# A change to a kernel

A Trainium2 kernel in raw Bass. Each change is traced through the code before it is run; then its result is given, and at the end why.

## The inputs

The reference program's inputs, by name, type and shape:

~~~text
x: float32 [8, 256, 256]
ctx_1024: float32 [8, 256, 256]
mask_BxS2_if1: int32 [8, 256]
mask_Bx1xS2_ik0: int32 [8, 1, 256]
g_xattn: float32 [4]
g_ffn: float32 [4]
L0_xattn_Wq: float32 [256, 256]
L0_xattn_Wk: float32 [256, 256]
L0_xattn_Wv: float32 [256, 256]
L0_xattn_Wcq: float32 [256, 256]
L0_xattn_Wck: float32 [256, 256]
L0_xattn_Wcv: float32 [256, 256]
L0_xattn_gamma: float32 [256]
L0_xattn_beta: float32 [256]
L0_xattn_W1: float32 [256, 256]
L0_xattn_b1: float32 [256]
L0_ffn_router_W: float32 [256, 15]
L0_ffn_router_b: float32 [15]
L0_ffn_sW1: float32 [256, 256]
L0_ffn_sb1: float32 [256]
L0_ffn_sW2: float32 [256, 256]
L0_ffn_sb2: float32 [256]
L0_ffn_eW1: float32 [15, 256, 256]
L0_ffn_eb1: float32 [15, 256]
L0_ffn_eW2: float32 [15, 256, 256]
L0_ffn_eb2: float32 [15, 256]
L1_xattn_Wq: float32 [256, 256]
L1_xattn_bq: float32 [256]
L1_xattn_Wk: float32 [256, 256]
L1_xattn_bk: float32 [256]
L1_xattn_Wv: float32 [256, 256]
L1_xattn_bv: float32 [256]
L1_xattn_Wo: float32 [256, 256]
L1_xattn_bo: float32 [256]
L1_ffn_gate_w: float32 [8, 256]
L1_ffn_expert_gate: float32 [8, 704, 256]
L1_ffn_expert_up: float32 [8, 704, 256]
L1_ffn_expert_down: float32 [8, 256, 704]
L1_ffn_shared_gate: float32 [704, 256]
L1_ffn_shared_up: float32 [704, 256]
L1_ffn_shared_down: float32 [256, 704]
L2_xattn_Wq: float32 [256, 256]
L2_xattn_bq: float32 [256]
L2_xattn_Wk: float32 [256, 256]
L2_xattn_bk: float32 [256]
L2_xattn_Wv: float32 [256, 256]
L2_xattn_bv: float32 [256]
L2_xattn_Wo: float32 [256, 256]
L2_xattn_bo: float32 [256]
L2_ffn_ln_gamma: float32 [256]
L2_ffn_ln_beta: float32 [256]
L2_ffn_Wr: float32 [8, 256]
L2_ffn_W12: float32 [8, 2048, 256]
L2_ffn_W3: float32 [8, 256, 1024]
L3_xattn_ln_gamma: float32 [256]
L3_xattn_ln_beta: float32 [256]
L3_xattn_w_q: float32 [256, 1024]
L3_xattn_w_kv: float32 [256, 2048]
L3_xattn_w_out: float32 [1024, 256]
L3_xattn_b_out: float32 [256]
L3_xattn_gate: float32 [1]
L3_ffn_shared_up: float32 [1, 256, 1024]
L3_ffn_shared_down: float32 [1, 1024, 256]
L3_ffn_routed_up: float32 [8, 256, 1024]
L3_ffn_routed_down: float32 [8, 1024, 256]
L3_ffn_router_w: float32 [256, 8]
~~~

## The kernel

This version passes the check below. Parts that the changes do not touch are left out, as marked.

~~~python
from contextlib import ExitStack
import numpy as np
import concourse.bass as bass
from concourse import mybir
from concourse.alu_op_type import AluOpType as ALU
F32 = mybir.dt.float32
F32R = mybir.dt.float32r
BF16 = mybir.dt.bfloat16
I32 = mybir.dt.int32
ACT = mybir.ActivationFunctionType
AX = mybir.AxisListType
P = 128
B = 8
S = 256
# ... lines 15 to 42 left out
    for _ in range(3):
# ... lines 44 to 80 left out
def moe_phase(nc, G, name, layer, E, K, FC, CG, R, NS, NRAW, EARLY, PER, glu, func, shared, w_dram, rw_dram, rb_dram=None,
# ... lines 82 to 94 left out
    RC = CW // NS
# ... lines 96 to 101 left out
    UE = NG * NS
# ... lines 103 to 107 left out
    assert FC % CG == 0 and CW % NS == 0 and ROWS <= XROWS and K * D * NGA <= R * WC
# ... lines 109 to 114 left out
    with ExitStack() as ctx:
# ... lines 116 to 207 left out
        for u in range(NE * UE):
            e, a = u // UE, u % UE * RC
            pieces.append((w_dram[e, u % UE // NS][:, u % NS * RC:(u % NS + 1) * RC], whi[:, e % R, a:a + RC], wlo[:, e % R, a:a + RC]))
# ... lines 211 to 222 left out
        with nc.Block() as block:
            @block.sync
            def _(sp):
# ... lines 226 to 233 left out
                if rb is not None:
                    sp.dma_start(rb[:, :], rb_dram.rearrange("(a d) -> a d", a=1).broadcast_to([P, E])).then_inc(loaded, 16)
# ... lines 236 to 249 left out
                if biases:
                    sp.dma_start(b1_sb[:, :, :].rearrange("p e f -> p (e f)"), w_bias[0].rearrange("(a e) f -> a (e f)", a=1).broadcast_to([P, NE * HC])).then_inc(bias_in, 16)
# ... lines 252 to 265 left out
                for u in range(U0, len(pieces)):
                    e, piece = divmod(u - NF, UE)
                    g = piece // NS
                    if piece % NS == 0 and R <= e < NE:
# ... lines 270 to 325 left out
            def _(pe):
# ... lines 327 to 333 left out
                def logits(t):
# ... lines 335 to 337 left out
                    for k in range(KC):
                        mm = pe.matmul(ltp[:, t, :], nT[t % 2][:, k, :], rw[:, k, :], start=(k == 0), stop=(k == KC - 1), skip_group_check=True)
                    mm.then_inc(lg_ready, 1)
                def ranks():
                    pe.wait_ge(mask_ready, 1)
                    for s in range(T - 1, 0, -1):
                        pe.matmul(rank[:, s:T, :], G["ones_bf"][:, :], Mb[:, 0:T - s, :], start=(s == T - 1), stop=False,
                                  skip_group_check=True)
                    pe.matmul(rank[:, :, :], G["before_bf"][:, :], Mb[:, :, :], start=False, stop=True, skip_group_check=True)
                    for t in range(T):
                        mm = pe.matmul(cntp, G["ones_bf"][:, :], Mb[:, t, :], start=(t == 0), stop=(t == T - 1), skip_group_check=True)
# ... lines 349 to 363 left out
                def up(i, e, s):
# ... lines 365 to 367 left out
                    pe.wait_ge(w_done, e * UE + (g + 1) * NS + NF)
# ... lines 369 to 640 left out
            def _(v):
                def bc_e(a):
                    return a[:, :].rearrange("p (t o) -> p t o", o=1).broadcast_to([P, T, E])
# ... lines 644 to 659 left out
                def route():
                    v.wait_ge(loaded, 16 * n_loads)
                    v.wait_ge(lg_ready, T)
                    if rb is not None:
                        v.tensor_tensor(lg[:, :, :], ltp[:, :, :], rb[:, :].rearrange("p (o e) -> p o e", o=1).broadcast_to([P, T, E]), ALU.add)
# ... lines 665 to 689 left out
                    iota = G["iota_e"][:, 0:E].rearrange("p (o e) -> p o e", o=1).broadcast_to([P, T, E])
# ... lines 691 to 746 left out
                    v.tensor_tensor(tE[:, :, :], cnt[:, :].rearrange("p (o e) -> p o e", o=1).broadcast_to([P, E, E]),
# ... lines 748 to 756 left out
                    v.tensor_tensor(lg[:, :, :], rank[:, :, :], offs[:, :].rearrange("p (o e) -> p o e", o=1).broadcast_to([P, T, E]), ALU.add)
# ... lines 758 to 784 left out
                    v.tensor_tensor(tB[:, :, :], ends[:, :].rearrange("p (o e) -> p o e", o=1).broadcast_to([P, NR, E]),
                                    G["iota_b"][:, 0:NR].rearrange("p (b o) -> p b o", o=1).broadcast_to([P, NR, E]), ALU.is_le)
# ... lines 787 to 792 left out
                    v.scalar_tensor_tensor(free_f[:, :, :], ends[:, :].rearrange("p (e o) -> p e o", o=1).broadcast_to([P, E, NG]), NG / BS,
                                           G["iota_e"][:, 0:NG].rearrange("p (o g) -> p o g", o=1).broadcast_to([P, E, NG]), ALU.mult, ALU.add)
# ... lines 795 to 920 left out
def constants():
# ... lines 922 to 926 left out
    return {
# ... lines 928 to 931 left out
        "below_e": np.broadcast_to((e[None, :] < e[:, None]).astype(np.float32), (P, 16, 16)).copy(),
        "iota_e": np.broadcast_to(e.astype(np.float32), (P, 16)).copy(),
        "iota_b": np.broadcast_to((BS * np.arange(64)).astype(np.float32), (P, 64)).copy(),
    }
def globals_of(nc, A):
    G = {
        "x": A.sb("x", [P, T, D]),
        "ident": A.sb("ident", [P, P]),
        "identr": A.sb("identr", [P, P], F32R),
# ... lines 941 to 963 left out
def moe_layer(nc, G, I, layer, jobs=(), first=(), ahead=None, narrow=None):
    if layer == 0:
        moe_phase(nc, G, "moe0", 0, E=15, K=3, FC=2, CG=2, R=8, NS=1, NRAW=3, glu=False, func=ACT.Relu, shared=True, w_dram=I["moe_w0"],
                  rw_dram=I["L0_ffn_router_W"].rearrange("(k p) e -> p k e", p=P), rb_dram=I["L0_ffn_router_b"],
                  w_bias=(I["moe_b1"], I["moe_b2"]), jobs=jobs, EARLY=3, PER=0, first=first, narrow=narrow)
    if layer == 1:
        moe_phase(nc, G, "moe1", 1, E=8, K=2, FC=6, CG=2, R=3, NS=2, NRAW=3, glu=True, func=ACT.Silu, shared=True, w_dram=I["moe_w1"],
                  rw_dram=I["rw1"].rearrange("(k p) e -> p k e", p=P), renorm=True, eps_sum=1e-20, jobs=jobs, EARLY=1, PER=2, first=first, narrow=narrow)
    if layer == 2:
        moe_phase(nc, G, "moe2", 2, E=8, K=2, FC=8, CG=2, R=2, NS=2, NRAW=2, glu=True, func=ACT.Silu, shared=False, w_dram=I["moe_w2"],
                  rw_dram=I["rw2"].rearrange("(k p) e -> p k e", p=P), eps_sum=1e-12, cap=640, clip=10000.0,
                  inner_norm=I["moe_ln"], jobs=jobs, EARLY=1, PER=0, first=first, ahead=ahead)
    if layer == 3:
        moe_phase(nc, G, "moe3", 3, E=8, K=2, FC=8, CG=4, R=3, NS=2, NRAW=4, glu=False, func=ACT.Gelu, shared=True, w_dram=I["moe_w3"],
                  rw_dram=I["L3_ffn_router_w"].rearrange("(k p) e -> p k e", p=P), add_input=True, EARLY=1, PER=3)
def pack_groups(ups, down, cg):
    e, _, f = ups[0].shape
# ... lines 981 to 1076 left out
def heads_phase(nc, G, I, name, layer, weights, w, inner, gate):
    H, dh = 16, 64
# ... lines 1079 to 1087 left out
    with ExitStack() as ctx:
# ... lines 1089 to 1114 left out
        o_ps = [ps(f"o{q}", [P, 512]) for q in range(2)]
# ... lines 1116 to 1137 left out
        def bc_t(a, n):
            return a.rearrange("p (o n) -> p o n", o=1).broadcast_to([P, TB, n])
        with nc.Block() as block:
            @block.sync
            def _(sp):
# ... lines 1143 to 1150 left out
                def row(dst, src, n):
                    sp.dma_start(dst, src.rearrange("(a d) -> a d", a=1).broadcast_to([P, n])).then_inc(rows_in, 16)
# ... lines 1153 to 1167 left out
            def _(pe):
# ... lines 1169 to 1189 left out
                def values(i, lo, s):
# ... lines 1191 to 1202 left out
                    for kc in range(KC):
                        mm = mm3(pe, o_ps[g % 2][:, 0:S], [a[:, kc, g, dh * e:dh * e + P] for a in V], [a[s % 4][:, kc, :] for a in pT],
                                 e == 0 and kc == 0, e == 1 and kc == KC - 1)
                    mm.then_inc(pv_done, 1)
                def project(i, lo, nxt):
                    wait(pe, ol_done, i, lo, NGR, (nxt + 1) * NGR)
                    out = o_ps[1][:, :].rearrange("p (t d) -> p t d", t=TB)
# ... lines 1210 to 1252 left out
            def _(act):
# ... lines 1254 to 1265 left out
                def o_hi(i, lo, turn, g):
# ... lines 1267 to 1269 left out
                    act.activation(OT[0][:, g, :], o_ps[g % 2][:, 0:S], ACT.Copy).then_inc(oh_done, 1)
# ... lines 1271 to 1283 left out
                for y in QT:
                    ins = act.activation(y[:, :, :], ident[:, 0:1].rearrange("p (a o) -> p a o", a=1).broadcast_to([P, H, S]), ACT.Copy, scale=0.0)
# ... lines 1286 to 1308 left out
            def _(v):
# ... lines 1310 to 1319 left out
                def o_lo(i, lo, turn, g):
                    wait(v, oh_done, i, lo, NGR, turn * NGR + g + 1)
                    v.tensor_tensor(OT[1][:, g, :], o_ps[g % 2][:, 0:S], OT[0][:, g, :].bitcast(F32), ALU.subtract).then_inc(ol_done, 1)
                def residual(i, lo, turn):
                    wait(v, out_ready, i, lo, 1, turn + 1)
                    out = o_ps[1][:, :].rearrange("p (t d) -> p t d", t=TB)
# ... lines 1326 to 1401 left out
            def _(pool):
                def normalize(i, lo, s):
                    wait(pool, r_done, i, lo, H, s + 1)
                    pool.tensor_tensor(p_sb[s % 4][:, :, :], p_sb[s % 4][:, :, :],
                                       ri[:, s % 4, :].rearrange("p (t o) -> p t o", o=1).broadcast_to([P, TB, S]), ALU.mult).then_inc(n_done, 1)
# ... lines 1407 to 1462 left out
def small_phase(nc, G, I, name, layer, weights, w, mask, biases, rotary):
    H, dh, L = 16, 16, 8
    NS = B * H
# ... lines 1466 to 1486 left out
    with ExitStack() as ctx:
# ... lines 1488 to 1490 left out
        x, ident, identr = G["x"], G["ident"], G["identr"]
# ... lines 1492 to 1520 left out
        o_ps = [ps(f"o{q}", [P, 512]) for q in range(2)]
# ... lines 1522 to 1532 left out
        def bc_t(a):
            return a.rearrange("p (o n) -> p o n", o=1).broadcast_to([P, TB, D])
        def both(bank):
            return bank[:, :].rearrange("p (c s) -> p c s", c=2)
        def rotate(e, b, kind, a1, a2):
            f = qf if kind == "q" else kf
            half = lambda y, i: y[:, :, :].rearrange("p t (h e d) -> p t h e d", e=2, d=8)[:, :, :, i, :]
            tab = lambda q, n: cs[:, :, q, :].rearrange("p t (o d) -> p t o d", o=1).broadcast_to([P, TB, n, 8])
# ... lines 1541 to 1552 left out
        with nc.Block() as block:
            @block.sync
            def _(sp):
# ... lines 1556 to 1563 left out
                def row(dst, src):
                    sp.dma_start(dst, src.rearrange("(a d) -> a d", a=1).broadcast_to([P, D])).then_inc(loaded, 16)
# ... lines 1566 to 1582 left out
            def _(pe):
                def scores(s):
# ... lines 1585 to 1594 left out
                    if rotary:
                        pe.matmul(bank[:, P:3 * P], ident16[:, :], tri[:, :, :], start=True, stop=False, skip_group_check=True)
                        pe.matmul(bank[:, 0:2 * P], q[:, h % 2, h // 2, 0:P], k[:, h // 2, :], start=False, stop=False, skip_group_check=True)
                        mm = pe.matmul(bank[:, 2 * P:3 * P], q[:, h % 2, h // 2, P:S], k[:, h // 2, 0:P], start=False, stop=True, skip_group_check=True)
                    else:
                        for t in range(TB):
                            mm = pe.matmul(bank[:, t * S:(t + 1) * S], q[:, h % 2, h // 2, t * P:(t + 1) * P], k[:, h // 2, :], start=(t == 0), stop=True,
                                           skip_group_check=True)
                    mm.then_inc(s_ready, 1)
                def shifted(s):
# ... lines 1605 to 1610 left out
                    if rotary:
                        if s == 0:
                            pe.wait_ge(dg_done, 1)
                        pe.matmul(bank[:, P:3 * P], tri[:, 0, :], dg[:, b, :, :], start=True, stop=False, skip_group_check=True)
                        pe.matmul(bank[:, 0:S], k[:, h // 2, 0:P], q[:, h % 2, h // 2, :], start=False, stop=False, skip_group_check=True)
                        mm = pe.matmul(bank[:, S:S + P], k[:, h // 2, P:S], q[:, h % 2, h // 2, 0:P], start=False, stop=True, skip_group_check=True)
                    else:
                        for c in range(KC):
                            mm = pe.matmul(bank[:, c * S:(c + 1) * S], k[:, h // 2, c * P:(c + 1) * P], q[:, h % 2, h // 2, :], start=(c == 0), stop=True,
                                           skip_group_check=True)
                    mm.then_inc(st_ready, 1)
                def values(s):
                    b, h = divmod(s, H)
                    g, half = h % 8, s // 8
                    if h == 0:
                        pe.wait_ge(v_ready, b + 1)
                    if g == 0 and half >= 2:
                        pe.wait_ge(on_done, half - 1)
                    out = o_ps[half % 2][:, 0:16 * (dh + 1)].rearrange("p (t h c) -> p t h c", t=2, h=8)
                    v = vp[b % 2]
                    if rotary and g == 0:
                        if s == 0:
                            pe.wait_ge(ind_done, 2)
                        pe.matmul(out[:, 1, :, :], ind[:, b, :], v[:, 1, 8 * (h // 8):8 * (h // 8) + 8, :], start=True, stop=False, skip_group_check=True)
                    pe.wait_ge(e_done, s + 1)
                    p = p_sb[s % 3]
                    if rotary:
                        blocks = [(0, 0, 0), (1, 0, P), (0, 1, 2 * P)]
                    else:
                        blocks = [(t, c, c * S + t * P) for c in range(KC) for t in range(TB)]
                    for i, (t, c, at) in enumerate(blocks):
                        mm = pe.matmul(out[:, t, g, :], p[:, at:at + P], v[:, c, h, :], start=(not rotary and g == 0 and i == 0),
                                       stop=(i == len(blocks) - 1), skip_group_check=True)
                    mm.then_inc(pv_done, 1)
                def project(bank, src, w_, swap=False):
                    for t in range(TB):
                        at = (1 - t if swap else t) * P
                        for k in range(KC):
                            mm = mm3(pe, bank[:, t * D:(t + 1) * D], [y[:, k, at:at + P] for y in src], [y[:, k, :] for y in w_],
                                     k == 0, k == KC - 1)
                    return mm
                def round_(kind, b, part):
                    pos = POS[(kind, b, part)]
                    bank = r_ps[pos % 2]
                    if pos >= 2:
                        before = ROUNDS[pos - 2][1:]
                        pe.wait_ge(rd_act if before[0] in ON_ACT else rd_dve, USED[before])
                    if kind == "nT":
                        pe.wait_ge(n_ready, b + 1)
                        for k in range(KC):
                            for t in range(TB):
                                mm = pe.transpose(bank[:, k * S + t * P:k * S + (t + 1) * P], n_sb[:, t, k * P:(k + 1) * P], ident[:, :])
                    elif kind == "q":
                        pe.wait_ge(rd_dve, done("nT", b))
                        mm = project(bank, nT, wq)
                    elif kind in ("qT", "kT"):
                        if part == 0:
                            pe.wait_ge(aux_done, b + 1)
                            pe.wait_ge(laid_lo, turn_of(b, kind[0]))
                        flat = (qs if kind == "qT" else ks)[:, :, :, :, :].rearrange("p t h g d -> p t (h g d)")
                        for c in range(2):
                            for t in range(TB):
                                at = c * S + (1 - t if kind == "qT" else t) * P
                                mm = pe.transpose(bank[:, at:at + P].bitcast(F32R), flat[:, t, (2 * part + c) * P:(2 * part + c + 1) * P], identr[:, :])
                    elif kind == "mt":
                        n = 4 * b + part
                        pe.wait_ge(mq_ready, n + 1)
                        mm = pe.transpose(bank[0:8, 0:P], mm_sb[n % 2][:, :, :, :].rearrange("p e a t -> p (e a t)"), ident[:, :])
                    elif kind == "OT":
                        pe.wait_ge(on_done, 2 * b + part + 1)
                        for t in range(TB):
                            mm = pe.transpose(bank[:, t * P:(t + 1) * P], o_sb[:, t, part * P:(part + 1) * P], ident[:, :])
                    else:
                        pe.wait_ge(rd_dve, done("OT", b, 1))
                        mm = project(bank, OT, wo, swap=True)
                    mm.then_inc(rd_ready, 1)
                for s in range(FIRST, max(LAST, NS + 2)):
                    if rotary and s == -26:
                        pe.wait_ge(masked, 1)
                        cnt = t_ps[0][:, 0:B * TB].rearrange("p (b t) -> p b t", t=TB)
                        pe.matmul(cnt, G["before_bf"][:, :], ok16[:, :, :], start=True, stop=False, skip_group_check=True)
                        pe.matmul(cnt[:, :, 1], G["ones_bf"][:, :], ok16[:, :, 0], start=False, stop=True, skip_group_check=True).then_inc(counted, 1)
                    if s == -8:
                        pe.wait_ge(cleared, 1)
                        if rotary:
                            pe.wait_ge(tri_ready, 1)
                    if rotary and s == -3:
                        pe.wait_ge(dg_done, 1)
                        for q in range(2):
                            pe.matmul(o_ps[q][:, :], G["ones_bf"][:, :], dgc[:, 4 * q:4 * q + 4, :], start=True, stop=True).then_inc(ind_ready, 1)
                    if 0 <= s + L < NS:
                        scores(s + L)
                    if 0 <= s < NS:
                        shifted(s)
                    for r in rounds_at(s):
# ... lines 1706 to 1711 stand in the diff
                    act.wait_ge(st_ready, s + 1)
                    if s >= 3:
                        act.wait_ge(pv_done, s - 2)
                    act.activation(p_sb[s % 3][:, :], t_ps[s % 2][:, 0:QB], ACT.Exp).then_inc(e_done, 1)
                def lay_hi(b, kind):
                    f, dst = (qf, qs) if kind == "q" else (kf, ks)
                    act.wait_ge(q_ready if kind == "q" else k_ready, b + 1)
                    if b > 0:
                        act.wait_ge(rd_ready, POS[(kind + "T", b - 1, 3)] + 1)
                    src = f[:, :, :].rearrange("p t (h d) -> p (t h) d", d=dh)
                    flat = dst[:, :, :, :, :].rearrange("p t h g d -> p (t h) g d")
                    src = src.rearrange("p n (o d) -> p n o d", o=1).broadcast_to([P, TB * H, 2, dh])
                    act.activation(flat[:, :, 0:2, :] if kind == "q" else flat[:, :, 0:3:2, :], src, ACT.Copy).then_inc(laid_hi, 1)
                def round_(kind, b, part):
                    pos = POS[(kind, b, part)]
                    bank = r_ps[pos % 2]
                    if kind == "nT":
                        act.wait_ge(rd_ready, pos + 1)
                        act.activation(nT[0][:, :, :], both(bank), ACT.Copy).then_inc(nT_hi, 1)
                    elif kind == "qT":
                        act.wait_ge(rd_ready, pos + 1)
                        if b >= 2:
                            act.wait_ge(st_ready, 16 * (b - 2) + 4 * part + 4)
                        for e in range(2):
                            ins = act.activation(QT[b % 2][64 * e:64 * e + 64, e, 2 * part:2 * part + 2, :], both(bank)[64 * e:64 * e + 64], ACT.Copy)
                        ins.then_inc(rd_act, 1)
                    elif kind == "mt":
                        n = 4 * b + part
                        act.wait_ge(rd_ready, pos + 1)
                        if n >= 2:
                            act.wait_ge(row_in, 32 * (n - 1))
                        act.activation(mT[n % 2][:, :], bank[0:8, 0:P], ACT.Copy, scale=-1.0)
                        act.drain().then_inc(mt_done, 1)
                        act.drain().then_inc(rd_act, 1)
                    elif kind == "OT":
                        act.wait_ge(rd_ready, pos + 1)
                        act.activation(OT[0][:, part, :], bank[:, 0:S], ACT.Copy).then_inc(OT_hi, 1)
                act.dma_start(mi[:, :], mask).then_inc(masks_in, 16)
                if rotary:
                    act.dma_start(cs[:, :, :, :], I["rotary"]).then_inc(tables_in, 16)
                    act.dma_start(tri_f[:, :], I["causal"][:, 0, 0:P]).then_inc(tables_in, 16)
                act.dma_start(bo[:, :], weights["bo"].rearrange("(a d) -> a d", a=1).broadcast_to([P, D])).then_inc(bo_in, 16)
                if rotary:
                    act.wait_ge(tables_in, 32)
                    act.activation(tri[:, :, :], tri_f[:, :].rearrange("p (o k) -> p o k", o=1).broadcast_to([P, 2, P]), ACT.Copy, scale=-1.0)
                    act.activation(ident16[:, :], ident[:, :], ACT.Copy)
                    act.drain().then_inc(tri_ready, 1)
                for s in range(FIRST, max(LAST, NS + 2)):
                    if 0 <= s < NS:
                        weights_of(s)
                    if rotary and s == -2:
                        for q in range(2):
                            act.wait_ge(ind_ready, q + 1)
                            act.activation(ind[:, 4 * q:4 * q + 4, :], o_ps[q][:, :].rearrange("p (b k) -> p b k", k=P), ACT.Copy).then_inc(ind_done, 1)
                    if s in LAY:
                        lay_hi(*LAY[s])
                    for r in rounds_at(s):
                        round_(*r)
            @block.vector
            def _(v):
                def largest(s):
                    b, h = divmod(s, H)
                    n, e, a = s // 4, h % 2, h % 4 // 2
                    v.wait_ge(s_ready, s + 1)
                    if h % 4 == (3 if rotary else 0) and n >= 2:
                        v.wait_ge(rd_ready, POS[("mt", (n - 2) // 4, (n - 2) % 4)] + 1)
                    m = m3 if rotary else mm_sb[n % 2]
                    v.tensor_reduce(m[:, e, a, :], s_ps[s % 2][:, 0:QB].rearrange("p (c k) -> p c k", c=MC), AX.X, ALU.max).then_inc(m_done, 1)
                    if h % 4 == 3:
                        if rotary:
                            v.drain()
                            v.tensor_tensor(mm_sb[n % 2][:, :, :, 0], m3[:, :, :, 0], m3[:, :, :, 1], ALU.max)
                            v.tensor_copy(mm_sb[n % 2][:, :, :, 1], m3[:, :, :, 2])
                        v.drain().then_inc(mq_ready, 1)
                def lay_lo(b, kind):
                    f, dst = (qf, qs) if kind == "q" else (kf, ks)
                    v.wait_ge(laid_hi, turn_of(b, kind))
                    src = f[:, :, :].rearrange("p t (h d) -> p (t h) d", d=dh)
                    flat = dst[:, :, :, :, :].rearrange("p t h g d -> p (t h) g d")
                    lo, hi = (2, 0) if kind == "q" else (1, 0)
                    v.tensor_tensor(flat[:, :, lo, :], src, flat[:, :, hi, :].bitcast(F32), ALU.subtract).then_inc(laid_lo, 1)
                def normalize(half):
# ... lines 1794 to 1797 left out
                    o = o_ps[half % 2][:, 0:16 * (dh + 1)].rearrange("p (n c) -> p n c", c=dh + 1)
# ... lines 1799 to 1801 left out
                    o4 = o_ps[half % 2][:, 0:16 * (dh + 1)].rearrange("p (t h c) -> p t h c", t=2, h=8)
                    r4 = ri[:, :].rearrange("p (t h o) -> p t h o", t=2, o=1).broadcast_to([P, 2, 8, dh])
# ... lines 1804 to 1852 left out
                for s in range(FIRST, max(LAST, NS + 2)):
                    if 0 <= s + L < NS:
# ... lines 1855 to 1873 left out
            def _(pool):
# ... lines 1875 to 1881 left out
                def aux(b):
                    if b > 0:
                        pool.wait_ge(rd_ready, POS[("kT", b - 1, 3)] + 1)
                    for t in range(TB):
                        cols = lambda y: y[:, TB * b + t:TB * b + t + 1].broadcast_to([P, H])
                        if rotary:
                            pool.tensor_copy(qs[:, t, :, 3, 0], kq[:, b, t:t + 1].broadcast_to([P, H]))
# ... lines 1889 to 1960 left out
def attention_layer(nc, G, I, layer, w=None):
# ... lines 1962 to 1971 left out
def single_phase(nc, G, I, name, weights, rows):
# ... lines 1973 to 1987 left out
    with ExitStack() as ctx:
# ... lines 1989 to 2012 left out
        before = sb("before", [P, P])
# ... lines 2014 to 2030 left out
        with nc.Block() as block:
            @block.sync
            def _(sp):
# ... lines 2034 to 2062 left out
                for r in range(0, XROWS, 512):
                    sp.dma_start(G["rows_x"][r:r + 512, :].rearrange("(p t) d -> p t d", p=P), zeros[:, :, :].broadcast_to([P, 4, D])).then_inc(zeroed, 16)
# ... lines 2065 to 2141 left out
            def _(act):
                def row(dst, src, n, done):
                    act.dma_start(dst, src.rearrange("(a n) -> a n", a=1).broadcast_to([P, n])).then_inc(done, 16)
# ... lines 2145 to 2154 left out
                act.activation(G["identr"][:, :], ident[:, :], ACT.Copy)
# ... lines 2156 to 2182 left out
            def _(v):
# ... lines 2184 to 2203 left out
                for _, k, name in ORDER:
# ... lines 2205 to 2223 left out
                    else:
# ... lines 2225 to 2265 left out
                        else:
                            v.tensor_tensor(a_sb[u][:, :, :], tiles, b1[:, :].rearrange("p (o d) -> p o d", o=1).broadcast_to([P, NT, D]),
# ... lines 2268 to 2311 left out
    I = {name[3:]: nc.dram_tensor(name, a.shape, mybir.dt.from_np(a.dtype), kind="ExternalInput").ap()
         for name, a in arrays.items()}
# ... lines 2314 to 2317 left out
~~~

## The check

Each version is built for the chip and then run in the instruction-level simulator with its race detector on. The run must end, and the outputs must be finite and agree with the reference within bounds. A version can fail by a data race, a semaphore race, a deadlock, NaN or inf, wrong values, a read of memory that it has not written, or a refusal by the build. The simulator fills memory that was never written with NaN and refuses most reads of bytes that still belong to an earlier tile.

## Change 1, to the kernel above

~~~diff
--- before.py
+++ after.py
@@ -1706,6 +1706,10 @@
                         round_(*r)
                     if 0 <= s - 1 < NS:
                         values(s - 1)
+                    if NS - H <= s < NS:
+                        wide = identr[:, 0:120].rearrange("p (o k) -> p o k", o=1).broadcast_to([P, 2, 120])
+                        for _ in range(2):
+                            pe.matmul(o_ps[(s - 1) // 8 % 2][:, 272:512], identr[:, :], wide, start=False, stop=True, skip_group_check=True)
             @block.scalar
             def _(act):
                 def weights_of(s):
~~~

### Trace

1. The single hunk adds, at the end of the PE loop body of `small_phase`, after `values(s - 1)`, two matmuls for each s with `NS - H <= s < NS`. They write PSUM `o_ps[(s - 1) // 8 % 2][:, 272:512]`, with `identr[:, :]` stationary and `wide` (a broadcast of `identr[:, 0:120]` to [128, 2, 120]) moving. The flags are `start=False, stop=True`. No wait or increment is added.

2. Range: `NS = B * H` = 128 and H = 16, so s runs from 112 to 127. The bank index is `(s - 1) // 8 % 2`:
- s = 112: 111 // 8 = 13, `o_ps[1]`.
- s = 113 to 120: half 14, `o_ps[0]`.
- s = 121 to 127: half 15, `o_ps[1]`.
This is always the bank that `values(s - 1)` has just written.

3. Shapes: the output has 240 fp32 columns, bytes 1088 to 2047 of one 2 KiB bank, and `wide` has 2 × 120 = 240 elements. Both operands are F32R in SBUF. `identr` is written in `single_phase` by `act.activation(G["identr"][:, :], ident[:, :], ACT.Copy)` and this phase's transposes already read it on PE. Whether the PE accepts a step-0 middle dim on a moving operand, the Trainium skill does not say, so a refusal by the build stays possible but is not shown.

4. Do the new matmuls disturb the real sums? `values` writes `o_ps[half % 2][:, 0:16 * (dh + 1)]`, columns 0 to 271, so the columns are disjoint. The Trainium skill, page "PSUM — Partial Sum Buffer", states that a matmul (transposes of 1- or 2-byte elements apart) clears written-bits only with `first_mm`. With `start=False` the bits of columns 0 to 271 stay as they are. At s = 113 the group's `start=True` matmul in `values(112)` has cleared the bank's bits, so the first new matmul overwrites columns 272 to 511 and later ones add 0 or 1. At s = 112 the start of half 13 cleared the bits likewise. No unwritten byte is read, and `normalize` reads only columns 0 to 271.

5. Who else touches these banks? DVE `normalize(half)` reads `o_ps[half % 2][:, 0:16 * (dh + 1)]`. Its waits, lines 1794 to 1797, are left out. The printed signal that covers the last write of a half is `mm.then_inc(pv_done, 1)` on the last matmul of `values`. The printed guard in the other direction is `if g == 0 and half >= 2: pe.wait_ge(on_done, half - 1)`.

6. First trip, s = 112. `values(111)` has h = 15, g = 7, half 13, so it is the last call of half 13 and raises `pv_done` to 112. From that value on, all of half 13 is in `o_ps[1]` and `normalize(13)` may read it. The two new matmuls come after the increment and write the same bank on all 128 partitions. They carry no increment and no wait on `on_done` precedes them. The last PE wait on `on_done` for this bank was `on_done >= 12` in `values(104)`, which covers only half 11. The "OT" round waits `on_done >= 2 * b + part + 1`; the value 14 for half 13 needs `values(111)` first, and the rounds at s = 112 stand before `values(111)`, so that wait has not been met here.

7. Could DVE be held until after them by a later signal? The next PE increments are in `shifted(113)`, `scores` (only while s + 8 < 128), the rounds and `values(112)`. The DVE loop order is mostly left out. No printed line makes `normalize(13)` wait on one of these later increments.

8. Are disjoint columns enough? The same PSUM page states that a TensorE write and a VectorE read on one bank and quadrant collide even at disjoint columns, and that guarding must be by bank. The write to columns 272 to 511 and the read of columns 0 to 271 are therefore a bank conflict with nothing ordering them.

9. Middle trips. For s = 113 to 119 the bank is `o_ps[0]`; `values(112)` waited `on_done >= 13`, so `normalize(12)` is finished, and `normalize(14)` needs `pv_done` = 120. These are ordered. At s = 120, `values(119)` ends half 14 and raises `pv_done` to 120, and the new matmuls then write `o_ps[0]` against `normalize(14)`: the same conflict again.

10. Last trips. For s = 121 to 127, `values(120)` waited `on_done >= 14`. At s = 127 the call is `values(126)`, and `values(127)` follows the new matmuls with its increment; the Trainium skill, page "TensorE: Matmul & The Clock Gate", states that matmuls complete in program order, so that increment covers them. Semaphore counts are unchanged, which rules out a new deadlock.

11. Weighing: values, bounds and semaphore counts hold. A refusal of the broadcast operand is possible but unsupported by any stated rule. The missing order between the new writes to `o_ps[1]` at s = 112 and the read in `normalize(13)` holds on every schedule unless a left-out DVE wait happens to cover it, and it recurs at s = 120 on `o_ps[0]`. The forecast is a PSUM bank conflict, first met at s = 112.

Verdict before the run: it fails with a data race (chance of passing: 20 in 100).

### Result

The version failed with a data race.

~~~text
PsumBankConflict: PSUM bank conflict (core 0): DVE READ(att1_o0) and the earlier PE WRITE(att1_o0) both use PSUM bank 4, partitions 0-31, and nothing orders them: the earlier instruction is PE instruction #4487 and engine DVE is only synchronized with PE instructions through #4485.
Prior Instruction I-13082 :  PE Matmult out=[dt.float32@att1_o0_set+272:[[512, 128], [1, 240]]] in=[dt.float32r@g_identr_set:[[128, 128], [0, 2], [1, 120]], dt.float32r@g_identr_set:[[128, 128], [1, 128]]] start_tensor_calc=False stop_tensor_calc=True tile_size=(128, 128) tile_position=(0, 0) 
Current Instruction I-14736 : DVE Reciprocal wait:S[att1_rd_ready]>=123 out=[dt.float32@att1_ri_set:[[16, 128], [1, 16]]] in=[dt.float32@att1_o0_set+16:[[512, 128], [17, 16]]] 
~~~

## Trying a fix

Step 9 found this at s = 120. The DVE Reciprocal reads att1_o0 from column 16 in `normalize(14)`; PE #4487 wrote att1_o0+272. DVE is synchronized only through #4485, likely the matmul raising `pv_done` to 120; the two added matmuls follow that increment.

~~~diff
--- before.py
+++ after.py
@@ -1642,4 +1642,8 @@
                         mm = pe.matmul(out[:, t, g, :], p[:, at:at + P], v[:, c, h, :], start=(not rotary and g == 0 and i == 0),
                                        stop=(i == len(blocks) - 1), skip_group_check=True)
+                    if NS - H <= s + 1 < NS:
+                        wide = identr[:, 0:120].rearrange("p (o k) -> p o k", o=1).broadcast_to([P, 2, 120])
+                        for _ in range(2):
+                            mm = pe.matmul(o_ps[half % 2][:, 272:512], identr[:, :], wide, start=False, stop=True, skip_group_check=True)
                     mm.then_inc(pv_done, 1)
                 def project(bank, src, w_, swap=False):
@@ -1707,8 +1711,4 @@
                     if 0 <= s - 1 < NS:
                         values(s - 1)
-                    if NS - H <= s < NS:
-                        wide = identr[:, 0:120].rearrange("p (o k) -> p o k", o=1).broadcast_to([P, 2, 120])
-                        for _ in range(2):
-                            pe.matmul(o_ps[(s - 1) // 8 % 2][:, 272:512], identr[:, :], wide, start=False, stop=True, skip_group_check=True)
             @block.scalar
             def _(act):
~~~

The same 32 matmuls now stand inside `values(111)` to `values(126)`, behind its `on_done` wait and before its one `pv_done` increment, so that increment covers them at both half ends, s = 112 and s = 120. Counts, banks and matmul order stay the same. The left-out waits of `normalize` are the risk: if they do not rest on `pv_done`, the conflict could return. That is unlikely, since DVE was already ordered up to #4485. Chance of passing: 93 in 100.

The patched version passed the check.

The run confirms that the check passes with each added pair placed ahead of the `pv_done` increment; it was not run on a chip. The patch cures the fault: it keeps all 32 matmuls, adds no wait, and gives up only that `pv_done` no longer rises before the added pair. "behind its `on_done` wait" holds only at g = 0; the later calls of a half rely on that earlier wait. The left-out waits of `normalize` were guessed at.

## Why change 1 failed

The Trainium skill, page "PSUM — Partial Sum Buffer", states that two engines on one bank and quadrant collide even at disjoint columns. Before the change, every write of `values` to a half stood at or before the matmul that raises `pv_done`, and matmuls complete in program order. The pair added at s = 120 comes after that matmul, and the message has DVE ordered only through #4485, two PE instructions before the #4487 that it conflicts with.

By the PSUM page, an overlap on a chip ends with status 1004 and can return wrong reads (not run).

The trace in hindsight. The bank rule of step 8 and the conflict of step 9 at s = 120 on `o_ps[0]` decided it. Step 11 is false in "first met at s = 112": the message names `att1_o0`, the bank of s = 120, while s = 112 writes `o_ps[1]`. Steps 6 and 7 rested on left-out DVE lines. The pair at s = 112 was not reported, so the end of step 8, "with nothing ordering them", is not borne out for s = 112, nor is the missing order that step 11 repeats for it. Likely the wait on `s_ready` in `largest` for `scores(121)`, issued at s = 113, orders it; `scores` stops after s = 119. The patched version puts that pair too before the `pv_done` increment, in `values(111)`, so it does not show whether that pair needed it. The doubt of step 3 is settled for the build, which accepted the step-0 operand.

To carry over. When a matmul is added into spare columns of a PSUM bank that another engine reads in the same quadrants, check that it stands after the PE wait that frees the bank and no later than some matmul whose increment the reader waits for before it reads. Test this at every trip where the bank changes hands, including those after other PE signals have stopped.
